# Graph attention layer followed by a top-two mixture-of-experts feed-forward

A Trainium2 kernel in Tile, and a series of changes to it. Each change is traced through the code, then its result is given.

The kernel normalises `x` in blocks of 512 tokens, transposes and projects them on TensorE, and uses a runtime flag to choose between a general attention body and one with separable weights. `finish_block` stores each block to `out`, and `route_block` picks two experts per token and writes one row per choice into per-expert lists in DRAM with indirect DMAs. The expert part then runs over tiles of `TT` = 351 listed rows: `fetch` loads rows and weights, `turn`, `up` and `down` compute, and `give` adds the weighted rows into `out` with accumulating indirect DMAs. `EARLY` full tiles are planned before the last attention round is finished, and the generator `ending` interleaves the finish of that round with them. Tile supplies the semaphores, `declare_no_dep` unlinks the list writes from one another, `after` puts each row load behind the writes in `listed`, and `fresh` empties `listed` around the branches.

## The inputs

The reference program's inputs, by name, type and shape:

~~~text
x: float32 [4096, 256]
adj: int32 [4096, 4096]
L0_gnn_W: float32 [4, 256, 64]
L0_gnn_a1: float32 [4, 64]
L0_gnn_a2: float32 [4, 64]
L0_gnn_Wr: float32 [256, 256]
L0_gnn_br: float32 [256]
L0_gnn_gamma: float32 [256]
L0_gnn_beta: float32 [256]
L0_ffn_Wg: float32 [256, 8]
L0_ffn_bg: float32 [8]
L0_ffn_W1: float32 [8, 256, 1024]
L0_ffn_b1: float32 [8, 1024]
L0_ffn_W2: float32 [8, 1024, 256]
L0_ffn_b2: float32 [8, 256]
~~~

## The kernel

This version passes the check below. Parts that the changes do not touch are left out, as marked.

~~~python
from contextlib import ExitStack
import concourse.bass as bass
import concourse.tile as tile
from concourse import bass_isa, mybir
from concourse._compat import with_exitstack
from concourse.bass import ts
from concourse.masks import make_identity
F32 = mybir.dt.float32
I32 = mybir.dt.int32
BF16 = mybir.dt.bfloat16
AF = mybir.ActivationFunctionType
OP = mybir.AluOpType
AX = mybir.AxisListType
PSUM = bass.MemoryType.PSUM
P = 128
EPS = 1e-5
SLOPE = 0.2
SPREAD = 40.0
BIG = 1e30
TINY = 1e-27
CH = 117
NCH = 3
TT = CH * NCH
LIST = 14 * TT
def over_partitions(vec, n):
    return bass.AP(tensor=vec.tensor, offset=vec.offset, ap=[[0, P], [1, n]])
@with_exitstack
def gat_then_moe(
    ctx: ExitStack,
    tc: tile.TileContext,
    x: bass.AP,
    adjT: bass.AP,
    W: bass.AP,
    a1: bass.AP,
    a2: bass.AP,
    Wr: bass.AP,
    br: bass.AP,
    gamma: bass.AP,
    beta: bass.AP,
    Wg: bass.AP,
    bg: bass.AP,
    W1: bass.AP,
    b1: bass.AP,
    W2: bass.AP,
    b2: bass.AP,
    out: bass.AP,
):
    nc = tc.nc
    N, D = x.shape
    H, _, K = W.shape
    E, _, F = W1.shape
    NT = N // P
    DC = D // P
    FC = F // P
    B = 512
    NB = N // B
    HB = 2
    R = HB * B
    NR = N // R
    EARLY = -(-(2 * (N - R) - E * (TT - 1)) // TT)
    LATE = (2 * N + E * (TT - 1)) // TT - EARLY
    SURE = 16
    KT = -(-N // TT)
    LAG = 6
    W_1, W_2, ID, FIRST, RW = D, D + 1, D + 2, D + 3, D + 4
    TB = B // P
    HK = H * K
    Q = 32
    const = ctx.enter_context(tc.tile_pool(name="const", bufs=1))
    small = ctx.enter_context(tc.tile_pool(name="small", bufs=3))
    ident = const.tile([P, P], F32)
    make_identity(nc, ident)
    lists = nc.dram_tensor("lists", [E * LIST, RW], F32, kind="Internal").ap()
    parts = nc.dram_tensor("parts", [H, N], F32, kind="Internal").ap()
    residual = nc.dram_tensor("residual", [N, D], F32, kind="Internal").ap()
    wg = const.tile([P, DC, Q], F32)
    nc.vector.memset(wg, 0.0)
    nc.scalar.dma_start(wg[:, :, :E], Wg.rearrange("(c p) e -> p c e", p=P))
    bgb = const.tile([P, E], F32)
    nc.scalar.dma_start(bgb, over_partitions(bg, E))
    def numbers(name, shape, pattern, base=0, step=0):
        t = const.tile(shape, F32, name=name)
        nc.gpsimd.iota(
            t, pattern=pattern, base=base, channel_multiplier=step,
            allow_small_or_imprecise_dtypes=True,
        )
        return t
    order = numbers("order", [P, E], [[-1, E]], base=E)
    token = numbers("token", [P, NT], [[P, NT]], step=1)
    filled = numbers("filled", [P, E], [[LIST, E]])
    starts = numbers("starts", [P, E], [[LIST, E]])
    ahead = numbers("ahead", [P, P], [[1, P]], step=-1)
    before = const.tile([P, P], BF16)
    nc.vector.tensor_scalar(before, ahead, 0.0, None, op0=OP.is_gt)
    all1 = const.tile([P, P], BF16)
    nc.vector.memset(all1, 1.0)
    steps = numbers("steps", [P, KT], [[TT, KT]])
    num = numbers("num", [P, LATE], [[1, LATE]])
    inside = numbers("inside", [CH, NCH], [[CH, NCH]], step=1)
    across = numbers("across", [P, CH], [[1, CH]])
    token16 = const.tile([P, 2], BF16)
    nc.vector.tensor_copy(token16, token[:, :2])
    others = const.tile([CH, E], F32)
    def rows_of(mat, b):
        return mat[ts(b, B), :].rearrange("(t p) d -> p t d", p=P)
    def rstd_of(var, n, part=1.0):
        v = small.tile([P, n], F32, tag="v", name="v")
        nc.vector.tensor_scalar(v, var, part, EPS, op0=OP.mult, op1=OP.add)
        s = small.tile([P, n], F32, tag="s", name="s")
        nc.scalar.activation(s, v, AF.Sqrt)
        r = small.tile([P, n], F32, tag="r", name="r")
        nc.vector.reciprocal(r, s)
        q = small.tile([P, n], F32, tag="q", name="q")
# ... lines 114 to 116 left out
        nc.vector.tensor_tensor(r, r, q, OP.mult)
        return r
    def mean_rstd(src):
        mv = small.tile([P, TB, 2], F32, tag="mv", name="mv")
        for t in range(TB):
            st = small.tile([P, 6], F32, tag="st", name="st")
            nc.vector.bn_stats(st, src[:, t, :])
            nc.vector.bn_aggr(mv[:, t, :], st)
        return mv, rstd_of(mv[:, :, 1], TB)
    def sums_of(name):
        return small.tile([P, TB], F32, tag=name, name=name)
    def spread(src, total, junk):
        off = sums_of("off")
        nc.vector.tensor_scalar(off, total, -1.0 / D, None, op0=OP.mult)
        square = sums_of("square")
        for t in range(TB):
            nc.scalar.activation(
                junk[:, t, :], src[:, t, :], AF.Square, bias=off[:, t : t + 1],
                accum_out=square[:, t : t + 1],
            )
        return off, square
    moe = ctx.enter_context(tc.tile_pool(name="moe", bufs=1))
    fin = ctx.enter_context(tc.tile_pool(name="fin", bufs=1))
    ps = ctx.enter_context(tc.tile_pool(name="ps", bufs=1, space=PSUM))
    gam = fin.tile([P, D], F32)
    bet = fin.tile([P, D], F32)
    hbar = fin.tile([P, H // 2], F32)
    home = [fin]
    def large(name):
        return home[0].tile([P, TB, D], F32, tag="large", name=name, bufs=3)
    def first_large(name):
        return fin.tile([P, TB, D], F32, tag="first", name=name, bufs=2)
    def loaded(name):
        return fin.tile([P, TB, D], F32, tag="loaded", name=name, bufs=2)
    def residuals(name):
        return fin.tile([P, TB, D], F32, tag="residual", name=name, bufs=1)
    def bank(shape, name):
        return ps.tile(shape, F32, tag="bank", name=name, bufs=3)
    tiny = fin.tile([P, 1], F32)
    nc.vector.memset(tiny, TINY)
    xr0 = moe.tile([CH, NCH, RW], F32)
    w10 = moe.tile([P, DC, F], F32)
    b1r = moe.tile([E * FC, P], F32)
    nc.gpsimd.dma_start(b1r, b1.rearrange("e (c p) -> (e c) p", p=P))
    b2r = moe.tile([E * DC, P], F32)
    nc.gpsimd.dma_start(b2r, b2.rearrange("e (c p) -> (e c) p", p=P))
    bT = moe.tile([P, FC + DC, E], F32)
    def turn_biases():
        pb = bank([P, E * FC + E * DC], "pb")
        nc.tensor.transpose(pb[:, : E * FC], b1r, ident[: E * FC, : E * FC])
        nc.tensor.transpose(pb[:, E * FC :], b2r, ident[: E * DC, : E * DC])
        nc.vector.tensor_copy(
            bT[:, :FC], pb[:, : E * FC].rearrange("p (e f) -> p f e", e=E)
        )
        nc.vector.tensor_copy(
            bT[:, FC:], pb[:, E * FC :].rearrange("p (e f) -> p f e", e=E)
        )
    plans = [moe]
    def moe_tile(name, shape, dtype=F32):
        return plans[0].tile(shape, dtype, name=name, bufs=1)
    def tables(tag, width):
        return {
            "expert": moe_tile(f"expert{tag}", [P, width]),
            "mark": moe_tile(f"mark{tag}", [P, width]),
            "own": moe_tile(f"own{tag}", [P, width, E]),
            "place": moe_tile(f"place{tag}", [P, width]),
            "rows": moe_tile(f"rows{tag}", [P, width]),
            "float": moe_tile(f"float{tag}", [P, 2, width]),
            "int": moe_tile(f"int{tag}", [P, 2, width], I32),
            "past": moe_tile(f"past{tag}", [P, width, E]),
            "upto": moe_tile(f"upto{tag}", [P, E]),
        }
    def whole(name, n, least):
        more = moe_tile(f"more{name}", [P, E, KT])
        less = moe_tile(f"less{name}", [P, E])
        nc.vector.tensor_scalar(less, n, least, None, op0=OP.subtract)
        nc.vector.tensor_tensor(
            more, less.unsqueeze(2).to_broadcast([P, E, KT]),
            steps.unsqueeze(1).to_broadcast([P, E, KT]), OP.is_gt,
        )
        tiles = moe_tile(f"tiles{name}", [P, E])
        nc.vector.tensor_reduce(tiles, more, AX.X, OP.add)
        return tiles
    def plan(t, width, n, tiles, used):
        wide = [P, width, E]
        upto, past, own, place = t["upto"], t["past"], t["own"], t["place"]
        nc.vector.tensor_copy(upto, tiles)
        for e in range(1, E):
            nc.vector.tensor_tensor(
                upto[:, e : e + 1], upto[:, e : e + 1], upto[:, e - 1 : e], OP.add
            )
        nc.vector.tensor_tensor(
            past, upto.unsqueeze(1).to_broadcast(wide),
            num[:, :width].unsqueeze(2).to_broadcast(wide), OP.is_le,
        )
        nc.vector.tensor_reduce(t["expert"], past, AX.X, OP.add)
        nc.vector.tensor_tensor(past, past, tiles.unsqueeze(1).to_broadcast(wide), OP.mult)
        nc.vector.tensor_reduce(place, past, AX.X, OP.add)
        nc.vector.tensor_tensor(place, num[:, :width], place, OP.subtract)
        nc.vector.tensor_scalar(
            t["mark"], t["expert"], -1.0, float(E), op0=OP.mult, op1=OP.add
        )
        nc.vector.tensor_tensor(
            own, t["mark"].unsqueeze(2).to_broadcast(wide),
            order.unsqueeze(1).to_broadcast(wide), OP.is_equal,
        )
        if used is not None:
            nc.vector.tensor_tensor(
                past, own, used.unsqueeze(1).to_broadcast(wide), OP.mult
            )
            nc.vector.tensor_reduce(t["rows"], past, AX.X, OP.add)
            nc.vector.tensor_tensor(place, place, t["rows"], OP.add)
        nc.vector.tensor_scalar(place, place, float(TT), None, op0=OP.mult)
        nc.vector.tensor_tensor(past, own, n.unsqueeze(1).to_broadcast(wide), OP.mult)
        nc.vector.tensor_reduce(t["rows"], past, AX.X, OP.add)
        nc.vector.tensor_tensor(t["rows"], t["rows"], place, OP.subtract)
        table = t["float"]
        nc.vector.tensor_scalar(table[:, 0], t["expert"], float(E - 1), None, op0=OP.min)
        nc.vector.scalar_tensor_tensor(
            table[:, 1], t["expert"], float(LIST), place, op0=OP.mult, op1=OP.add
        )
        nc.vector.tensor_scalar(
            table[:, 1], table[:, 1], filled[:, E - 1 :], None, op0=OP.min
        )
        nc.vector.tensor_copy(t["int"], table)
        return t
    early, rest = tables("e", EARLY), {}
    used = moe_tile("used", [P, E])
    count = moe_tile("count", [P, 1], I32)
    def plan_early():
        n = moe_tile("ne", [P, E])
        nc.vector.tensor_tensor(n, filled, starts, OP.subtract)
        tiles = whole("e", n, TT - 0.5)
        plan(early, EARLY, n, tiles, None)
        nc.vector.tensor_tensor(used, early["upto"], tiles, OP.subtract)
        nc.vector.tensor_scalar(used, used, -1.0, float(EARLY), op0=OP.mult, op1=OP.add)
        nc.vector.tensor_scalar(used, used, 0.0, None, op0=OP.max)
        nc.vector.tensor_tensor(used, used, tiles, OP.min)
    def plan_rest():
        plans[0] = work
        rest.update(tables("r", LATE))
        n = moe_tile("nr", [P, E])
        nc.vector.tensor_tensor(n, filled, starts, OP.subtract)
        left = moe_tile("left", [P, E])
        nc.vector.scalar_tensor_tensor(
            left, used, -float(TT), n, op0=OP.mult, op1=OP.add
        )
        tiles = whole("r", left, 0.0)
        plan(rest, LATE, n, tiles, used)
        nc.vector.tensor_copy(count, rest["upto"][:, E - 1 :])
        wide = [CH, LATE, E]
        spare = moe_tile("spare", [CH, LATE, NCH])
        nc.vector.tensor_copy(spare, inside[:, 0:1].unsqueeze(2).to_broadcast(spare.shape))
        theirs = moe_tile("theirs", [CH, LATE])
        nc.vector.tensor_tensor(
            rest["past"][:CH], rest["own"][:CH], others.unsqueeze(1).to_broadcast(wide), OP.mult
        )
        nc.vector.tensor_reduce(theirs, rest["past"][:CH], AX.X, OP.add)
        nc.vector.tensor_scalar(theirs, theirs, inside[:, 0:1], None, op0=OP.subtract)
        new = moe_tile("new", [CH, LATE])
        nc.vector.tensor_scalar(new, rest["place"][:CH], 0.0, None, op0=OP.is_equal)
        nc.vector.scalar_tensor_tensor(
            new, rest["expert"][:CH], float(E), new, op0=OP.is_lt, op1=OP.mult
        )
        nc.vector.tensor_tensor(theirs, theirs, new, OP.mult)
        nc.vector.tensor_tensor(spare[:, :, 0], spare[:, :, 0], theirs, OP.add)
        zeros = moe_tile("zeros", [CH, NCH * RW])
        nc.gpsimd.memset(zeros, 0.0)
        ends = moe_tile("ends", [1, E], I32)
        nc.vector.tensor_copy(ends, filled[0:1, :])
        for e in range(E):
            end = nc.values_load(
                ends[0:1, e : e + 1], engines=[mybir.EngineType.Pool],
                min_val=e * LIST, max_val=e * LIST + N,
                skip_runtime_bounds_check_because="a list holds each token at most once",
            )
            nc.gpsimd.dma_start(
                lists[bass.ds(end, TT), :].rearrange("(p c) d -> p (c d)", p=CH), zeros
            )
        rest["spare"] = spare
    listed = []
    def after(ins, other, reason):
        tc.add_manual_dep(
            ins, other.name,
            mybir.DependencyInfo(mybir.DependencyClass.Sync, mybir.DependencyReason.DATA),
            reason=reason,
        )
    why = "the table holds nothing else"
    def entry(t, row, i, top):
        return nc.values_load(
            t["int"][0:1, row, i : i + 1], engines=[mybir.EngineType.SP],
            min_val=0, max_val=top, skip_runtime_bounds_check_because=why,
        )
    def load_rows_of(t, i, xr):
        first = entry(t, 1, i, E * LIST - TT)
        ins = nc.sync.dma_start(
            xr, lists[bass.ds(first, TT), :].rearrange("(c p) d -> p c d", p=CH)
        ).ins
        for i in listed:
            after(ins, i, "rows of the tile")
    def load_first(t, i, w1):
        e = entry(t, 0, i, E - 1)
        nc.sync.dma_start(w1, W1[bass.ds(e, 1)].rearrange("o (c p) f -> p (o c) f", p=P))
    with ExitStack() as layer:
        gat = layer.enter_context(tc.tile_pool(name="gat", bufs=1))
        wall = gat.tile([P, DC, HK + 2 * H], F32)
        wr = gat.tile([P, DC, D], F32)
        brm = gat.tile([P, D], F32)
        ab = large("ab").rearrange("p t d -> p (t d)")[:, : 2 * HK]
        ab = ab.rearrange("p (s k) -> p s k", s=2)
        for c in range(DC):
# ... lines 328 to 337 left out
        for c in range(DC):
            pr = large("wa").rearrange("p t d -> p (t d)")[:, : 2 * HK]
            pr = pr.rearrange("p (s k) -> p s k", s=2)
            nc.vector.tensor_tensor(
                pr, wall[:, c : c + 1, :HK].to_broadcast([P, 2, HK]), ab, OP.mult
            )
            nc.vector.tensor_reduce(
                wall[:, c, HK:], pr.rearrange("p s (h k) -> p (s h) k", h=H), AX.X, OP.add
            )
        nc.vector.tensor_scalar(brm, brm, -1.0, None, op0=OP.add)
        sq = gat.tile([P, H], F32)
        nc.vector.tensor_tensor(sq, wall[:, 0, HK : HK + H], wall[:, 0, HK : HK + H], OP.mult)
        for c in range(1, DC):
            s2 = gat.tile([P, H], F32, name=f"s2{c}")
# ... lines 352 to 355 left out
        long = gat.tile([P, H], F32)
        nc.gpsimd.partition_all_reduce(long, sq, P, bass_isa.ReduceOp.add)
        limit = gat.tile([P, H], F32)
        nc.scalar.activation(limit, long, AF.Sqrt, scale=1.01 * D)
        wide = gat.tile([P, 1], F32)
        nc.vector.tensor_reduce(wide, limit, AX.X, OP.max)
        flag = gat.tile([P, 1], I32)
        nc.vector.tensor_scalar(flag, wide, 0.5 * SPREAD, None, op0=OP.is_gt)
        ha = gat.tile([P, NT, HK], F32)
        unit = gat.tile([P, NT, H, HB + 1], F32)
        nc.gpsimd.memset(unit, 0.0)
        sums = gat.tile([P, DC, NB], F32)
        eb = gat.tile([P, NT, H], F32)
        acc = [
            [
                ps.tile([P, B], F32, tag=f"acc{half}{i}", name=f"acc{half}{i}")
# ... lines 372 to 375 left out
        den = ps.tile([P, B], F32, tag="den")
        nc.vector.memset(den, 0.0)
        turned = {}
        def norm_block(b):
            xb = loaded("xb")
            nc.sync.dma_start(xb, rows_of(x, b))
            mv, r = mean_rstd(xb)
            pt = [bank([P, B], f"pt{c}") for c in range(DC)]
            for t in range(TB):
                xn = fin.tile([P, D], F32, tag="xn", name="xn", bufs=2)
                nc.vector.tensor_scalar(
                    xn, xb[:, t, :], mv[:, t, 0:1], r[:, t : t + 1],
                    op0=OP.subtract, op1=OP.mult,
                )
                for c in range(DC):
                    nc.tensor.transpose(pt[c][:, ts(t, P)], xn[:, ts(c, P)], ident)
            xT = (first_large if b < 2 else large)("xT")
            xT = xT.rearrange("p t d -> p (t d)").rearrange("p (c i) -> p c i", c=DC)
            for c in range(DC):
                nc.scalar.activation(
                    xT[:, c, :], pt[c], AF.Copy, accum_out=sums[:, c, b : b + 1]
                )
            turned[b] = xT
        def project_block(b, apart):
            xT = turned[b]
            sc = small.tile([P, TB, 2 * H], F32, tag="sc", name="sc")
# ... lines 402 to 443 left out
            part = small.tile([P, H, TB], F32, tag="part", name="part")
# ... lines 445 to 454 left out
            sp = small.tile([H * TB, P], F32, tag="sp", name="sp")
# ... lines 456 to 460 left out
        def load_rows(er, b, n):
            src = parts[:, b * B : (b + n) * B]
            nc.scalar.dma_start(
                er,
                bass.AP(
                    tensor=src.tensor, offset=src.offset, ap=[[0, P], [N, H], [1, n * B]]
                ),
            )
        def mean_of_h():
            xm = small.tile([P, DC], F32, tag="xm", name="xm", bufs=1)
            nc.vector.tensor_reduce(xm, sums, AX.X, OP.add)
            nc.vector.tensor_scalar(xm, xm, 1.0 / N, None, op0=OP.mult)
            pm = bank([P, H // 2], "pm")
            for i in range(H // 2):
                for c in range(DC):
                    nc.tensor.matmul(
                        pm[:, i : i + 1], wall[:, c, ts(i, P)], xm[:, c : c + 1],
                        start=(c == 0), stop=(c == DC - 1),
                    )
            nc.vector.tensor_scalar(hbar, pm, TINY, None, op0=OP.mult)
        def load_adj(pool, rows, j, n, bufs):
            at = pool.tile([P, n, len(rows)], I32, tag="adj", name="adj", bufs=bufs)
            nc.sync.dma_start(
                at,
                adjT[j * P : (j + n) * P, rows.start : rows.stop].rearrange(
                    "(t p) i -> p t i", p=P
                ),
            )
            return at
        last = [None]
        def queue(ins):
            if last[0] is not None:
                tc.add_manual_dep(
                    ins.ins, last[0],
                    mybir.DependencyInfo(
                        mybir.DependencyClass.NoSync, mybir.DependencyReason.DATA
                    ),
                    reason="the order of the tiles in TensorE",
                )
            last[0] = ins.ins.name
        def sum_rows(w, j, halves):
            for half in halves:
                for h in (1, 0, 3, 2):
                    queue(nc.tensor.matmul(
                        acc[half][h // 2][ts(h % 2, K), :], ha[:, j, ts(h, K)], w[half][h],
                        start=(j == 0), stop=(j == NT - 1),
                    ))
        def sum_weights(w, j, halves):
            for half in halves:
                for h in reversed(range(H)):
                    queue(nc.tensor.matmul(
                        den[h * Q : h * Q + HB, :],
                        unit[:, j, h, 1 - half : 1 - half + HB], w[half][h],
                        start=(j == 0 and half == 0), stop=(j == NT - 1 and half == HB - 1),
                    ))
        def attend(w, j, halves):
            for add in (sum_rows, sum_weights) if j % 2 == 0 else (sum_weights, sum_rows):
                add(w, j, halves)
        def route_block(b, y, total, junk):
# ... lines 520 to 523 left out
            xe = fin.tile([P, TB, RW], F32, tag="xe", name="xe", bufs=2)
# ... lines 525 to 544 left out
            lT = small.tile([P, P], F32, tag="lT", name="lT", bufs=1)
# ... lines 546 to 549 left out
            lg = small.tile(full, F32, tag="lg", name="lg")
# ... lines 551 to 554 left out
            oh = small.tile([P, 2, TB, E], F32, tag="oh", name="oh")
            m = small.tile([P, 2, TB], F32, tag="mm", name="mm")
            for k in range(2):
# ... lines 558 to 563 left out
                f = small.tile([P, TB], F32, tag="first", name="first")
# ... lines 565 to 573 left out
            d = small.tile([P, TB], F32, tag="d", name="d")
            nc.vector.tensor_tensor(d, m[:, 1, :], m[:, 0, :], OP.subtract)
            p2 = small.tile([P, TB], F32, tag="p2", name="p2")
            nc.scalar.activation(p2, d, AF.Exp)
            p1 = small.tile([P, TB], F32, tag="p1", name="p1")
# ... lines 579 to 582 left out
            nc.vector.scalar_tensor_tensor(
                xe[:, :, ID], p1, 0.0, token[:, ts(b, TB)], op0=OP.mult, op1=OP.add
            )
            yield
            on = small.tile([P, TB + 1, E], BF16, tag="on", name="on")
            nc.vector.tensor_tensor(on[:, :TB], oh[:, 0], oh[:, 1], OP.add)
            nc.vector.memset(on[:, TB], 0.0)
            pk = bank([P, TB + 1, E], "pk")
            nc.tensor.matmul(pk, before, on, start=True, stop=False)
            for t in range(TB):
                nc.tensor.matmul(
                    pk[:, t + 1 :, :], all1,
                    on[:, t : t + 1, :].to_broadcast([P, TB - t, E]),
                    start=False, stop=(t == TB - 1),
                )
            rank = small.tile(full, F32, tag="rank", name="rank")
            nc.vector.tensor_tensor(
                rank, pk[:, :TB], filled.unsqueeze(1).to_broadcast(full), OP.add
            )
            nc.vector.tensor_tensor(filled, filled, pk[:, TB], OP.add)
            nc.vector.tensor_tensor(
                oh, oh, rank.unsqueeze(1).to_broadcast([P, 2, TB, E]), OP.mult
            )
            pos = small.tile([P, 2, TB], F32, tag="pos", name="pos")
            nc.vector.tensor_reduce(pos, oh, AX.X, OP.add)
            at = small.tile([P, 2, TB], I32, tag="at", name="at")
            nc.vector.tensor_copy(at, pos)
            if b == 0:
                missed = small.tile([P, 2, E], F32, tag="missed", name="missed", bufs=1)
                nc.vector.tensor_tensor(
                    missed, rank[:, :2], starts.unsqueeze(1).to_broadcast([P, 2, E]),
                    OP.subtract,
                )
                nc.vector.scalar_tensor_tensor(
                    missed, on[:, :2], -BIG, missed, op0=OP.mult, op1=OP.add
                )
                nc.vector.tensor_tensor(
                    missed, token[:, :2].unsqueeze(2).to_broadcast([P, 2, E]), missed,
                    OP.subtract,
                )
                po = bank([CH, E], "po")
                hit = home[0].tile([P, 2, E, CH], BF16, tag="large", name="hit", bufs=3)
                for t in range(2):
                    nc.vector.tensor_tensor(
                        hit[:, t], across.unsqueeze(1).to_broadcast([P, E, CH]),
                        missed[:, t].unsqueeze(2).to_broadcast([P, E, CH]), OP.is_equal,
                    )
                for e in range(E):
                    for t in range(2):
                        nc.tensor.matmul(
                            po[:, e : e + 1], hit[:, t, e, :], token16[:, t : t + 1],
                            start=(t == 0), stop=(t == 1),
                        )
                nc.vector.tensor_copy(others, po)
            for t in range(TB):
                for k in range(2):
                    ins = nc.gpsimd.indirect_dma_start(
                        lists, bass.IndirectOffsetOnAxis(ap=at[:, k, t : t + 1], axis=0),
                        xe[:, t, :], None,
                    ).ins
                    for i in listed:
                        tc.declare_no_dep(ins, i.name, reason="other places of the lists")
                    listed.append(ins)
        def finish_blocks(a):
            u = fin.tile([P, HB, H // 2, B], F32, tag="u", name="u", bufs=1)
            ud = fin.tile([P, B], F32, tag="ud", name="ud", bufs=1)
            for half in range(HB):
                for i in range(H // 2):
                    nc.scalar.activation(
                        u[:, half, i], acc[half][i], AF.Identity, bias=hbar[:, i : i + 1]
                    )
            nc.scalar.activation(ud, den, AF.Identity, bias=tiny)
            yield
            pd = bank([P, TB, H, Q], "pd")
            for t in range(TB):
                nc.tensor.transpose(
                    pd[:, t].rearrange("p h q -> p (h q)"), ud[:, ts(t, P)], ident
                )
            z = small.tile([P, TB, H, HB], F32, tag="z", name="z")
            nc.vector.reciprocal(z, pd[:, :, :, :HB])
            yield
            for half in range(HB):
                yield from finish_block(a * HB + half, u[:, half], z[:, :, :, half])
        def finish_block(b, u, z):
            xb = loaded("xf")
            nc.sync.dma_start(xb, rows_of(x, b))
            nc.gpsimd.tensor_tensor(
                xb, xb, bet.unsqueeze(1).to_broadcast([P, TB, D]), OP.add
            )
            rb = residuals("rb")
            nc.sync.dma_start(rb, rows_of(residual, b))
            y = large("y")
            for t in range(TB):
                if t % 2 == 0:
                    pt = bank([P, 2, HK], "ptr")
                for i in range(H // 2):
                    nc.tensor.transpose(pt[:, t % 2, ts(i, P)], u[:, i, ts(t, P)], ident)
# ... lines 680 to 684 left out
                if t % 2:
                    yield
            m = large("m")
            nc.scalar.activation(m, y, AF.Relu, scale=-1.0)
            nc.scalar.activation(m, m, AF.Exp, scale=-1.0)
# ... lines 690 to 708 left out
                    y[:, t, :], y[:, t, :], r[:, t : t + 1], xb[:, t, :],
                    op0=OP.mult, op1=OP.add, accum_out=total[:, t : t + 1],
                )
            nc.gpsimd.dma_start(rows_of(out, b), y)
            yield from route_block(b, y, total, m)
        def first_tile():
            plan_early()
            load_rows_of(early, 0, xr0)
            load_first(early, 0, w10)
        def fresh():
            last[0] = None
            listed.clear()
        norm_block(0)
        norm_block(1)
        turn_biases()
        general = nc.values_load(
            flag[0:1, 0:1], min_val=0, max_val=1,
            skip_runtime_bounds_check_because="a comparison gives 0 or 1",
        )
        fresh()
        with tc.If(general > 0) as chosen:
            with tc.tile_pool(name="gen", bufs=2) as work:
                home[0] = work
                full = [P, H, B]
                for b in range(NB):
# ... lines 734 to 737 left out
                for b in range(NB):
                    mine = range(b * B, (b + 1) * B)
                    rows = work.tile(full, F32, tag="er", name="er", bufs=1)
                    load_rows(rows, b, 1)
                    top = work.tile(full, F32, tag="top", name="top", bufs=1)
                    nc.vector.memset(top, -BIG)
                    for j in range(NT):
                        if j % TB == 0:
                            at = load_adj(work, mine, j, TB, 2)
                        off = work.tile([P, B], F32, tag="off", name="off")
                        nc.vector.tensor_scalar(
                            off, at[:, j % TB, :], 0.0, -BIG, op0=OP.is_le, op1=OP.mult
                        )
                        for h in range(H):
# ... lines 752 to 755 left out
                    mx = work.tile(full, F32, tag="mx", name="mx", bufs=1)
                    nc.gpsimd.partition_all_reduce(mx, top, P, bass_isa.ReduceOp.max)
                    nc.vector.tensor_tensor(mx, mx, rows, OP.add)
                    nc.vector.scalar_tensor_tensor(
                        mx, mx, SLOPE, mx, op0=OP.mult, op1=OP.max
                    )
                    for j in range(NT):
                        if j % TB == 0:
                            at = load_adj(work, mine, j, TB, 2)
                        off = work.tile([P, B], F32, tag="off", name="off")
                        nc.vector.tensor_scalar(
                            off, at[:, j % TB, :], 0.0, -BIG, op0=OP.is_le, op1=OP.mult
                        )
                        w = work.tile(full, F32, tag="w", name="w", bufs=3)
                        for h in range(H):
                            nc.vector.tensor_scalar(
                                w[:, h, :], rows[:, h, :], eb[:, j, h : h + 1], None,
                                op0=OP.add,
                            )
                        nc.vector.scalar_tensor_tensor(
                            w, w, SLOPE, w, op0=OP.mult, op1=OP.max
                        )
                        nc.vector.tensor_tensor(w, w, mx, OP.subtract)
                        nc.vector.tensor_tensor(
                            w, w, off.unsqueeze(1).to_broadcast(full), OP.add
                        )
                        nc.scalar.activation(w, w, AF.Exp)
# ... lines 783 to 785 left out
                            pass
                first_tile()
                home[0] = fin
        fresh()
        with chosen.Else():
            with tc.tile_pool(name="sep", bufs=2) as work:
                def load_mask(a, j):
                    at = load_adj(work, range(a * R, (a + 1) * R), j, 1, 3)
                    am = work.tile([P, R], BF16, tag="am", name="am", bufs=3)
                    nc.scalar.activation(am, at[:, 0], AF.Relu)
                    nc.scalar.activation(am, am, AF.Sign)
                    return am
                def rows_parts():
                    return work.tile([P, H, R], F32, tag="er", name="er", bufs=2)
                def weigh(er, am, j, halves):
                    here = slice(halves[0] * B, (halves[-1] + 1) * B)
                    w = [[] for half in range(HB)]
                    for h in range(H):
                        wh = work.tile([P, R], F32, tag="w", name="w", bufs=10)
                        nc.vector.scalar_tensor_tensor(
                            wh[:, here], er[:, h, here], eb[:, j, h : h + 1], am[:, here],
                            op0=OP.max, op1=OP.mult,
                        )
                        for half in range(HB):
                            w[half].append(wh[:, ts(half, B)])
                    return w
                both = list(range(HB))
                project_block(0, True)
# ... lines 814 to 847 left out
    work = ctx.enter_context(tc.tile_pool(name="ffn", bufs=2))
    early_rows = [xr0]
    def fetch(t, i):
        if t is early:
            xr = early_rows[i]
        else:
            xr = work.tile([CH, NCH, RW], F32, tag="xr", name="xr")
            load_rows_of(t, i, xr)
        if t is early and i == 0:
            w1 = w10
        else:
            w1 = work.tile([P, DC, F], F32, tag="w1", name="w1")
            load_first(t, i, w1)
        e = entry(t, 0, i, E - 1)
        w2 = work.tile([P, FC, D], F32, tag="w2", name="w2")
        nc.sync.dma_start(w2, W2[bass.ds(e, 1)].rearrange("o (c p) d -> p (o c) d", p=P))
        spread = [P, FC + DC, E]
        bo = work.tile(spread, F32, tag="bo", name="bo")
        nc.vector.tensor_tensor(
            bo, bT, t["own"][:, i, :].unsqueeze(1).to_broadcast(spread), OP.mult
        )
        bias = work.tile([P, FC + DC], F32, tag="bias", name="bias", bufs=3)
        nc.vector.tensor_reduce(bias, bo, AX.X, OP.add)
        ids = work.tile([CH, NCH], I32, tag="ids", name="ids", bufs=EARLY + LAG)
        if t is early:
            nc.vector.tensor_copy(ids, xr[:, :, ID])
        else:
            no = work.tile([CH, NCH], F32, tag="no", name="no")
            nc.vector.scalar_tensor_tensor(
                no, inside, t["rows"][:CH, i : i + 1], t["spare"][:, i, :],
                op0=OP.is_ge, op1=OP.mult,
            )
            nc.vector.tensor_tensor(ids, no, xr[:, :, ID], OP.add)
        mark = t["mark"][:CH, i : i + 1]
        one = work.tile([CH, NCH], F32, tag="one", name="one")
        nc.vector.scalar_tensor_tensor(
            one, xr[:, :, FIRST], mark, xr[:, :, W_1], op0=OP.is_equal, op1=OP.mult
        )
        share = work.tile([CH, NCH], F32, tag="share", name="share", bufs=EARLY + LAG)
        nc.vector.scalar_tensor_tensor(
            share, xr[:, :, FIRST], mark, xr[:, :, W_2], op0=OP.not_equal, op1=OP.mult
        )
        nc.vector.tensor_tensor(share, share, one, OP.add)
        return xr, w1, w2, bias, ids, share, out[: N - R] if t is early else out
    def turn(job):
        xr = job[0]
        xT = work.tile([P, DC, TT], F32, tag="xT", name="xT")
        for c in range(DC):
            pt = bank([P, TT], "pt")
            for k in range(NCH):
                nc.tensor.transpose(
                    pt[:, ts(k, CH)], xr[:, k, ts(c, P)], ident[:CH, :CH]
                )
            if c % 2 == 0:
                nc.scalar.copy(xT[:, c, :], pt)
            else:
                nc.vector.tensor_copy(xT[:, c, :], pt)
        return xT
    turns = [0]
    def up(job, xT, meanwhile=lambda: None):
        hT = work.tile([P, FC, TT], F32, tag="hT", name="hT")
        for f in range(FC):
            ph = ps.tile([P, TT], F32, tag=("acc00", "acc01", "acc10")[turns[0] % 3], name="ph")
            turns[0] += 1
            for c in range(DC):
                nc.tensor.matmul(
                    ph, job[1][:, c, ts(f, P)], xT[:, c, :],
                    start=(c == 0), stop=(c == DC - 1),
                )
            nc.scalar.activation(hT[:, f, :], ph, AF.Gelu, bias=job[3][:, f : f + 1])
            if f == 0:
                meanwhile()
        return hT
    def down(job, hT):
        yT = work.tile([P, DC, TT], F32, tag="yT", name="yT")
        for c in range(DC):
            py = ps.tile([P, TT], F32, tag=("acc11", "den")[c % 2], name="py")
            for f in range(FC):
                nc.tensor.matmul(
                    py, job[2][:, f, ts(c, P)], hT[:, f, :],
                    start=(f == 0), stop=(f == FC - 1),
                )
            nc.vector.tensor_scalar(
                yT[:, c, :], py, job[3][:, FC + c : FC + c + 1], None, op0=OP.add
            )
        return yT
    def scatter(job, o, k):
        nc.gpsimd.indirect_dma_start(
            job[6], bass.IndirectOffsetOnAxis(ap=job[4][:, k : k + 1], axis=0),
            o[:, k, :], None, compute_op=OP.add,
        )
    def give(job, yT):
        o = work.tile([CH, NCH, D], F32, tag="o", name="o", bufs=LAG)
        for k in range(NCH):
            po = bank([CH, D], "po")
            for c in range(DC):
                nc.tensor.transpose(po[:, ts(c, P)], yT[:, c, ts(k, CH)], ident)
            nc.vector.tensor_scalar(
                o[:, k, :], po, job[5][:, k : k + 1], None, op0=OP.mult
            )
            scatter(job, o, k)
    def down_and_give(job, hT, b2s):
        o = work.tile([CH, NCH, D], F32, tag="o", name="o", bufs=LAG)
        for k in range(NCH):
            po = bank([CH, D], "po")
            for f in range(FC):
                nc.tensor.matmul(
                    po, hT[:, f, ts(k, CH)], job[2][:, f, :],
                    start=(f == 0), stop=(f == FC - 1),
                )
            nc.vector.scalar_tensor_tensor(
                o[:, k, :], po, job[5][:, k : k + 1], b2s[:, k, :],
                op0=OP.mult, op1=OP.add,
            )
            scatter(job, o, k)
    fresh()
    ending = finish_blocks(NR - 1)
    next(ending)
    done = [False]
    def between():
        for _ in range(2):
            if not done[0] and next(ending, "end") == "end":
                done[0] = True
                plan_rest()
    todo = [(early, i) for i in range(EARLY)] + [(rest, i) for i in range(SURE)]
    b2b = work.tile([CH, D], F32, bufs=1)
    b2s = work.tile([CH, NCH, D], F32, bufs=1)
    job = fetch(*todo[0])
    for i in range(1, EARLY):
        xr = work.tile([CH, NCH, RW], F32, tag="early", name="early", bufs=EARLY - 1)
        load_rows_of(early, i, xr)
        early_rows.append(xr)
    xT = turn(job)
    made = None
    for i in range(len(todo)):
        final = i + 1 == len(todo)
        if not final:
            nxt = fetch(*todo[i + 1])
        if i == EARLY + 2:
            e = entry(rest, 0, SURE - 1, E - 1)
            nc.sync.dma_start(b2b, b2[bass.ds(e, 1)].to_broadcast([CH, D]))
        hT = up(job, xT, (lambda: give(*made)) if made else (lambda: None))
        between()
        if final:
            for k in range(NCH):
                nc.vector.tensor_scalar(
                    b2s[:, k, :], b2b, job[5][:, k : k + 1], None, op0=OP.mult
                )
            down_and_give(job, hT, b2s)
        else:
            xT = turn(nxt)
            made = (job, down(job, hT))
# ... lines 1000 to 1010 left out
_INS = [
# ... lines 1012 to 1015 left out
def kernel(**inputs):
# ... lines 1017 to 1021 left out
    for name in _INS:
# ... lines 1023 to 1025 left out
        args.append(
            nc.dram_tensor(f"in_{name}", a.shape, mybir.dt.from_np(a.dtype), kind="ExternalInput").ap()
        )
    args.append(nc.dram_tensor("out_0", inputs["x"].shape, F32, kind="ExternalOutput").ap())
# ... lines 1030 to 1034 left out
~~~

## The check

Each version is built for the chip and then run in the instruction-level simulator with its race detector on. The run must end, and the outputs must be finite and agree with the reference within bounds. A version can fail by a data race (a PSUM bank conflict among them), a semaphore race, a deadlock, NaN or inf, wrong values, a read of memory that it has not written, or a refusal by the build. The simulator fills memory that was never written with NaN and refuses most reads of bytes that still belong to an earlier tile. Tile gives a tile its slot at its first write; tiles of one tag take their slots in the order in which the code first writes them, while other ready work may be reordered; a deadlock over slots is found when the kernel is built.

## Change 1, to the kernel above

~~~diff
--- before.py
+++ after.py
@@ -18,7 +18,7 @@
 SPREAD = 40.0
 BIG = 1e30
 TINY = 1e-27
-CH = 117
+CH = 110
 NCH = 3
 TT = CH * NCH
 LIST = 14 * TT
@@ -59,7 +59,7 @@
     NR = N // R
     EARLY = -(-(2 * (N - R) - E * (TT - 1)) // TT)
     LATE = (2 * N + E * (TT - 1)) // TT - EARLY
-    SURE = 16
+    SURE = 17
     KT = -(-N // TT)
     LAG = 6
     W_1, W_2, ID, FIRST, RW = D, D + 1, D + 2, D + 3, D + 4
@@ -294,6 +294,7 @@
                 lists[bass.ds(end, TT), :].rearrange("(p c) d -> p (c d)", p=CH), zeros
             )
         rest["spare"] = spare
+    stored = []
     listed = []
     def after(ins, other, reason):
         tc.add_manual_dep(
@@ -868,7 +869,7 @@
         )
         bias = work.tile([P, FC + DC], F32, tag="bias", name="bias", bufs=3)
         nc.vector.tensor_reduce(bias, bo, AX.X, OP.add)
-        ids = work.tile([CH, NCH], I32, tag="ids", name="ids", bufs=EARLY + LAG)
+        ids = work.tile([CH, NCH], I32, tag="ids", name="ids", bufs=LAG + 2)
         if t is early:
             nc.vector.tensor_copy(ids, xr[:, :, ID])
         else:
@@ -883,12 +884,12 @@
         nc.vector.scalar_tensor_tensor(
             one, xr[:, :, FIRST], mark, xr[:, :, W_1], op0=OP.is_equal, op1=OP.mult
         )
-        share = work.tile([CH, NCH], F32, tag="share", name="share", bufs=EARLY + LAG)
+        share = work.tile([CH, NCH], F32, tag="share", name="share", bufs=LAG + 2)
         nc.vector.scalar_tensor_tensor(
             share, xr[:, :, FIRST], mark, xr[:, :, W_2], op0=OP.not_equal, op1=OP.mult
         )
         nc.vector.tensor_tensor(share, share, one, OP.add)
-        return xr, w1, w2, bias, ids, share, out[: N - R] if t is early else out
+        return xr, w1, w2, bias, ids, share
     def turn(job):
         xr = job[0]
         xT = work.tile([P, DC, TT], F32, tag="xT", name="xT")
@@ -933,7 +934,7 @@
         return yT
     def scatter(job, o, k):
         nc.gpsimd.indirect_dma_start(
-            job[6], bass.IndirectOffsetOnAxis(ap=job[4][:, k : k + 1], axis=0),
+            out, bass.IndirectOffsetOnAxis(ap=job[4][:, k : k + 1], axis=0),
             o[:, k, :], None, compute_op=OP.add,
         )
     def give(job, yT):
~~~

This change shrinks a tile to 330 rows, sets `SURE` to 17, gives `ids` and `share` `LAG + 2` buffers, and makes every scatter name all of `out`. Two things are to be checked: whether `ids` and `share` slots free without a cycle when early scatters are ordered against `finish_block`'s stores, and whether `EARLY`, `SURE` and `LIST` at the new size cover each listed row exactly once.

`scatter` now names all of `out`, so Tile orders it against each `nc.gpsimd.dma_start(rows_of(out, b), y)`, the later-written instruction behind the earlier. Iteration i writes `fetch` of tile i+1, then `up`, in which `give(*made)` scatters tile i−1, then `between()` with its stores. At the `fetch` of tile j only j−2, j−1 and j are unscattered: 3 of `LAG + 2` = 8 slots of `ids` and of `share`. Tile j reuses the slot of j−8, scattered in iteration j−7, before the `fetch` in iteration j−1. All these waits point back in code order, so no cycle closes.

`TT` is 330. Full tiles number floor(n/330) per expert, together at least (2(N−R) − 329E)/330, whose ceiling is `EARLY`. The late plan adds `used` to `place` and takes ceil(left/330) tiles, at most `LATE` in all. Those of the 17 past the count have no `own` entry and read zeros, adding shares of 0. `LIST` = 4620 holds N rows plus 330 zeros up to N = 4290; 14·351 did up to N = 4563, and no multiple of `R` = 1024, as N is, lies between.

Verdict: it passes the check.

Result: the version passed the check.

## Change 2, to the kernel above

~~~diff
--- before.py
+++ after.py
@@ -18,7 +18,7 @@
 SPREAD = 40.0
 BIG = 1e30
 TINY = 1e-27
-CH = 117
+CH = 110
 NCH = 3
 TT = CH * NCH
 LIST = 14 * TT
@@ -59,7 +59,7 @@
     NR = N // R
     EARLY = -(-(2 * (N - R) - E * (TT - 1)) // TT)
     LATE = (2 * N + E * (TT - 1)) // TT - EARLY
-    SURE = 16
+    SURE = 17
     KT = -(-N // TT)
     LAG = 6
     W_1, W_2, ID, FIRST, RW = D, D + 1, D + 2, D + 3, D + 4
@@ -309,11 +309,9 @@
         )
     def load_rows_of(t, i, xr):
         first = entry(t, 1, i, E * LIST - TT)
-        ins = nc.sync.dma_start(
+        nc.sync.dma_start(
             xr, lists[bass.ds(first, TT), :].rearrange("(c p) d -> p c d", p=CH)
-        ).ins
-        for i in listed:
-            after(ins, i, "rows of the tile")
+        )
     def load_first(t, i, w1):
         e = entry(t, 0, i, E - 1)
         nc.sync.dma_start(w1, W1[bass.ds(e, 1)].rearrange("o (c p) f -> p (o c) f", p=P))
~~~

This change shrinks a tile to 330 rows, sets `SURE` to 17, and drops the manual dependencies that `load_rows_of` put on the instructions in `listed`. Two things are to be checked: whether each read of `lists` still waits for every `indirect_dma_start` whose rows it takes, given the `declare_no_dep` calls in `route_block`, and whether `EARLY`, `LATE` and `SURE` fit the lists at the new tile size.

Every `indirect_dma_start` in `route_block` names all of `lists`, and `load_rows_of` reads `lists[bass.ds(first, TT), :]` at an offset held in a register. In Tile's access history that read overlaps each of the writes. `tc.declare_no_dep(ins, i.name, ...)` pairs one list write with an earlier one; no pair contains a read. The read-after-write edges therefore stand, the same kind of edge that puts late reads behind the `zeros` writes, which never enter `listed`. A read after the branches also follows the whole `If`/`Else`, which is scheduled as a unit.

`TT` becomes 3 · 110 = 330. Late tiles number the sum of ceil(left/330), at most (2N + 329E)//330 − `EARLY`, which is `LATE`; early ones are full by the matching lower bound in `EARLY`. A late tile past the count gets `expert` = E and an empty `own`, starts at `filled[:, E - 1 :]` and reads only zeros, so 17 unconditional tiles take no row twice. `LIST` − `TT` = 4290 leaves room for N tokens per list: the old 4563 did, and no multiple of `R` = 1024, as N is, lies between.

Verdict: it passes the check.

Result: the version passed the check.

## Change 3, to the kernel above

~~~diff
--- before.py
+++ after.py
@@ -786,7 +786,7 @@
                             pass
                 first_tile()
                 home[0] = fin
-        fresh()
+        last[0] = None
         with chosen.Else():
             with tc.tile_pool(name="sep", bufs=2) as work:
                 def load_mask(a, j):
~~~

This change replaces the `fresh()` call before `chosen.Else()` with a reset of `last[0]` alone, so `listed` keeps its entries there. Two things are to be checked: whether every instruction that `load_rows_of` waits for through `listed` runs on the branch that is taken, and whether the `declare_no_dep` calls of `route_block` in that branch name only writes they may be unordered with.

`first_tile` plans from `filled`, which `route_block` raises, so the `If` body puts its list writes into `listed`, `TB` · 2 = 8 per block, before its `first_tile()`. `last[0] = None` leaves them there. `fetch` reads `xr0` after the join whichever body ran, so the `Else` body has to fill it through `load_rows_of(early, 0, xr0)` too. There `for i in listed:` gives the load a Sync dependency on every `If` write beside its own.

The `If` body runs only when `general > 0`, the `Else` body only when it does not. The load depends on each `If` write, and those writes belong to the other body of the same `If`/`Else`, which Tile schedules as one unit. The load cannot start, `xr0` stays unfilled, the `Else` body cannot end, and `fetch(*todo[0])` with every tile behind it waits on that body.

At the second place, `declare_no_dep` now also names `If` writes. Two writes of opposite bodies never run together, so that loses no order; the unmeetable wait leaves the build without a schedule.

Verdict: it deadlocks.

Result: the version deadlocked.

~~~text
DeadlockException: Deadlock detected!
  line 1030, in kernel: with tile.TileContext(nc) as tc:
~~~

## Change 4, on top of change 1

~~~diff
--- before.py
+++ after.py
@@ -98,8 +98,11 @@
     num = numbers("num", [P, LATE], [[1, LATE]])
     inside = numbers("inside", [CH, NCH], [[CH, NCH]], step=1)
     across = numbers("across", [P, CH], [[1, CH]])
-    token16 = const.tile([P, 2], BF16)
-    nc.vector.tensor_copy(token16, token[:, :2])
+    token16 = const.tile([P, TB, 2], BF16)
+    nc.vector.tensor_copy(token16[:, :, 0], token[:, :1].to_broadcast([P, TB]))
+    nc.vector.tensor_scalar(
+        token16[:, :, 1], token[:, :TB], token[:, :1], None, op0=OP.subtract
+    )
     others = const.tile([CH, E], F32)
     def rows_of(mat, b):
         return mat[ts(b, B), :].rearrange("(t p) d -> p t d", p=P)
@@ -265,8 +268,7 @@
         plan(rest, LATE, n, tiles, used)
         nc.vector.tensor_copy(count, rest["upto"][:, E - 1 :])
         wide = [CH, LATE, E]
-        spare = moe_tile("spare", [CH, LATE, NCH])
-        nc.vector.tensor_copy(spare, inside[:, 0:1].unsqueeze(2).to_broadcast(spare.shape))
+        spare = moe_tile("spare", [CH, LATE])
         theirs = moe_tile("theirs", [CH, LATE])
         nc.vector.tensor_tensor(
             rest["past"][:CH], rest["own"][:CH], others.unsqueeze(1).to_broadcast(wide), OP.mult
@@ -279,7 +281,7 @@
             new, rest["expert"][:CH], float(E), new, op0=OP.is_lt, op1=OP.mult
         )
         nc.vector.tensor_tensor(theirs, theirs, new, OP.mult)
-        nc.vector.tensor_tensor(spare[:, :, 0], spare[:, :, 0], theirs, OP.add)
+        nc.vector.tensor_scalar(spare, theirs, inside[:, 0:1], None, op0=OP.add)
         zeros = moe_tile("zeros", [CH, NCH * RW])
         nc.gpsimd.memset(zeros, 0.0)
         ends = moe_tile("ends", [1, E], I32)
@@ -609,32 +611,37 @@
             at = small.tile([P, 2, TB], I32, tag="at", name="at")
             nc.vector.tensor_copy(at, pos)
             if b == 0:
-                missed = small.tile([P, 2, E], F32, tag="missed", name="missed", bufs=1)
+                each = [P, TB, E]
+                missed = small.tile(each, F32, tag="missed", name="missed", bufs=1)
                 nc.vector.tensor_tensor(
-                    missed, rank[:, :2], starts.unsqueeze(1).to_broadcast([P, 2, E]),
+                    missed, rank, starts.unsqueeze(1).to_broadcast(each), OP.subtract
+                )
+                nc.vector.scalar_tensor_tensor(
+                    missed, on[:, :TB], -BIG, missed, op0=OP.mult, op1=OP.add
+                )
+                nc.vector.tensor_tensor(
+                    missed, token[:, :TB].unsqueeze(2).to_broadcast(each), missed,
                     OP.subtract,
                 )
-                nc.vector.scalar_tensor_tensor(
-                    missed, on[:, :2], -BIG, missed, op0=OP.mult, op1=OP.add
-                )
-                nc.vector.tensor_tensor(
-                    missed, token[:, :2].unsqueeze(2).to_broadcast([P, 2, E]), missed,
-                    OP.subtract,
-                )
-                po = bank([CH, E], "po")
-                hit = home[0].tile([P, 2, E, CH], BF16, tag="large", name="hit", bufs=3)
-                for t in range(2):
+                po = bank([CH, E, 2], "po")
+                hits = []
+                for t in range(TB):
+                    if t % 2 == 0:
+                        hit = home[0].tile(
+                            [P, 2, E, CH], BF16, tag="large", name="hit", bufs=3
+                        )
                     nc.vector.tensor_tensor(
-                        hit[:, t], across.unsqueeze(1).to_broadcast([P, E, CH]),
+                        hit[:, t % 2], across.unsqueeze(1).to_broadcast([P, E, CH]),
                         missed[:, t].unsqueeze(2).to_broadcast([P, E, CH]), OP.is_equal,
                     )
+                    hits.append(hit[:, t % 2])
                 for e in range(E):
-                    for t in range(2):
+                    for t in range(TB):
                         nc.tensor.matmul(
-                            po[:, e : e + 1], hit[:, t, e, :], token16[:, t : t + 1],
-                            start=(t == 0), stop=(t == 1),
+                            po[:, e], hits[t][:, e, :], token16[:, t],
+                            start=(t == 0), stop=(t == TB - 1),
                         )
-                nc.vector.tensor_copy(others, po)
+                nc.vector.tensor_reduce(others, po, AX.X, OP.add)
             for t in range(TB):
                 for k in range(2):
                     ins = nc.gpsimd.indirect_dma_start(
@@ -716,9 +723,6 @@
             plan_early()
             load_rows_of(early, 0, xr0)
             load_first(early, 0, w10)
-        def fresh():
-            last[0] = None
-            listed.clear()
         norm_block(0)
         norm_block(1)
         turn_biases()
@@ -726,7 +730,7 @@
             flag[0:1, 0:1], min_val=0, max_val=1,
             skip_runtime_bounds_check_because="a comparison gives 0 or 1",
         )
-        fresh()
+        last[0] = None
         with tc.If(general > 0) as chosen:
             with tc.tile_pool(name="gen", bufs=2) as work:
                 home[0] = work
@@ -787,7 +791,7 @@
                             pass
                 first_tile()
                 home[0] = fin
-        fresh()
+        last[0] = None
         with chosen.Else():
             with tc.tile_pool(name="sep", bufs=2) as work:
                 def load_mask(a, j):
@@ -875,7 +879,8 @@
         else:
             no = work.tile([CH, NCH], F32, tag="no", name="no")
             nc.vector.scalar_tensor_tensor(
-                no, inside, t["rows"][:CH, i : i + 1], t["spare"][:, i, :],
+                no, inside, t["rows"][:CH, i : i + 1],
+                t["spare"][:, i : i + 1].to_broadcast([CH, NCH]),
                 op0=OP.is_ge, op1=OP.mult,
             )
             nc.vector.tensor_tensor(ids, no, xr[:, :, ID], OP.add)
@@ -932,11 +937,19 @@
                 yT[:, c, :], py, job[3][:, FC + c : FC + c + 1], None, op0=OP.add
             )
         return yT
+    given = [[], []]
     def scatter(job, o, k):
-        nc.gpsimd.indirect_dma_start(
+        if k == 0:
+            given[:] = [given[1], []]
+        ins = nc.gpsimd.indirect_dma_start(
             out, bass.IndirectOffsetOnAxis(ap=job[4][:, k : k + 1], axis=0),
             o[:, k, :], None, compute_op=OP.add,
-        )
+        ).ins
+        for i in given[1]:
+            tc.declare_no_dep(ins, i.name, reason="other rows of the result")
+        for i in given[0] + stored:
+            after(ins, i, "rows of the tile ahead")
+        given[1].append(ins)
     def give(job, yT):
         o = work.tile([CH, NCH, D], F32, tag="o", name="o", bufs=LAG)
         for k in range(NCH):
@@ -961,7 +974,6 @@
                 op0=OP.mult, op1=OP.add,
             )
             scatter(job, o, k)
-    fresh()
     ending = finish_blocks(NR - 1)
     next(ending)
     done = [False]
~~~

This change draws spare tokens from `TB` tiles, removes `fresh` while keeping `listed`, and gives `scatter` explicit dependencies through `given` and `stored`. Two things are to be checked: whether every entry of `listed` that `load_rows_of` waits for lies on the path executed, and whether all three scatters of a tile follow the stores to `out` whose rows they add to, given what `stored` holds.

With `fresh` gone, nothing empties `listed`. Both bodies run `route_block` before planning from `filled`, and each block appends 8 writes. After the join, `for i in range(1, EARLY):` calls `load_rows_of(early, i, xr)`, whose `for i in listed:` adds a Sync dependency on the writes of both bodies.

Only one body executes. The row load inside `Else` waits for the skipped `If` writes. The wait cannot be met: a deadlock.

At the second place, `nc.gpsimd.dma_start(rows_of(out, b), y)` discards its instruction, so it adds nothing to `stored`; Tile's own edges still put scatters behind stores, as both name `out`. A second fault remains: scatters of one tile are unlinked while `spare` gives a partition's padding one id in all three columns, an unordered accumulate. That shows only in a run, and the deadlock is found at the build.

Verdict: it deadlocks.

Result: the version deadlocked.

~~~text
DeadlockException: Deadlock detected!
  line 1043, in kernel: with tile.TileContext(nc) as tc:
~~~

## Change 5, on top of change 2

~~~diff
--- before.py
+++ after.py
@@ -294,13 +294,6 @@
                 lists[bass.ds(end, TT), :].rearrange("(p c) d -> p (c d)", p=CH), zeros
             )
         rest["spare"] = spare
-    listed = []
-    def after(ins, other, reason):
-        tc.add_manual_dep(
-            ins, other.name,
-            mybir.DependencyInfo(mybir.DependencyClass.Sync, mybir.DependencyReason.DATA),
-            reason=reason,
-        )
     why = "the table holds nothing else"
     def entry(t, row, i, top):
         return nc.values_load(
@@ -634,13 +627,10 @@
                 nc.vector.tensor_copy(others, po)
             for t in range(TB):
                 for k in range(2):
-                    ins = nc.gpsimd.indirect_dma_start(
+                    nc.gpsimd.indirect_dma_start(
                         lists, bass.IndirectOffsetOnAxis(ap=at[:, k, t : t + 1], axis=0),
                         xe[:, t, :], None,
-                    ).ins
-                    for i in listed:
-                        tc.declare_no_dep(ins, i.name, reason="other places of the lists")
-                    listed.append(ins)
+                    )
         def finish_blocks(a):
             u = fin.tile([P, HB, H // 2, B], F32, tag="u", name="u", bufs=1)
             ud = fin.tile([P, B], F32, tag="ud", name="ud", bufs=1)
@@ -713,9 +703,6 @@
             plan_early()
             load_rows_of(early, 0, xr0)
             load_first(early, 0, w10)
-        def fresh():
-            last[0] = None
-            listed.clear()
         norm_block(0)
         norm_block(1)
         turn_biases()
@@ -723,7 +710,7 @@
             flag[0:1, 0:1], min_val=0, max_val=1,
             skip_runtime_bounds_check_because="a comparison gives 0 or 1",
         )
-        fresh()
+        last[0] = None
         with tc.If(general > 0) as chosen:
             with tc.tile_pool(name="gen", bufs=2) as work:
                 home[0] = work
@@ -784,7 +771,7 @@
                             pass
                 first_tile()
                 home[0] = fin
-        fresh()
+        last[0] = None
         with chosen.Else():
             with tc.tile_pool(name="sep", bufs=2) as work:
                 def load_mask(a, j):
@@ -886,7 +873,7 @@
             share, xr[:, :, FIRST], mark, xr[:, :, W_2], op0=OP.not_equal, op1=OP.mult
         )
         nc.vector.tensor_tensor(share, share, one, OP.add)
-        return xr, w1, w2, bias, ids, share, out[: N - R] if t is early else out
+        return xr, w1, w2, bias, ids, share
     def turn(job):
         xr = job[0]
         xT = work.tile([P, DC, TT], F32, tag="xT", name="xT")
@@ -931,7 +918,7 @@
         return yT
     def scatter(job, o, k):
         nc.gpsimd.indirect_dma_start(
-            job[6], bass.IndirectOffsetOnAxis(ap=job[4][:, k : k + 1], axis=0),
+            out, bass.IndirectOffsetOnAxis(ap=job[4][:, k : k + 1], axis=0),
             o[:, k, :], None, compute_op=OP.add,
         )
     def give(job, yT):
@@ -958,7 +945,6 @@
                 op0=OP.mult, op1=OP.add,
             )
             scatter(job, o, k)
-    fresh()
     ending = finish_blocks(NR - 1)
     next(ending)
     done = [False]
~~~

This change removes `listed`, `after`, `fresh` and the `declare_no_dep` calls, leaves the order of the writes to `lists` to Tile, and makes every scatter name all of `out`. Two things are to be checked: whether `load_rows_of` is ordered behind every write to `lists` that it reads, and whether early scatters into `out` and the stores of `finish_block` can be ordered without a cycle over slots.

Each `indirect_dma_start` of `route_block` names all of `lists`, and no `declare_no_dep` exempts it, so Tile orders every list write behind the one before. `load_rows_of` reads `lists` at a register offset, which overlaps all of them, so it waits for the last write and through the chain for each earlier one. Such a wait is for the full increment of 16, which per the Trainium skill's page "DMA: Bandwidth & Descriptors" means that all data has landed. Writes inside a branch precede a read after the join, since the `If` blocks are units.

A store of `finish_block` written by `between()` in iteration i follows the scatters of tiles up to i−1 and precedes those of tile i, which `give(*made)` writes in iteration i+1. Both name `out`, so each waits only for earlier-written ones. At the `fetch` of tile j, tiles j−2, j−1 and j hold `ids` and `share`: 3 of `EARLY + LAG` slots. Each `o` is filled and scattered inside one `give` or `down_and_give`, with 6 slots. Every dependency and slot wait points back in code order, so no circle exists.

Verdict: it passes the check.

Result: the version passed the check.

## Change 6, on top of change 1

~~~diff
--- before.py
+++ after.py
@@ -98,8 +98,11 @@
     num = numbers("num", [P, LATE], [[1, LATE]])
     inside = numbers("inside", [CH, NCH], [[CH, NCH]], step=1)
     across = numbers("across", [P, CH], [[1, CH]])
-    token16 = const.tile([P, 2], BF16)
-    nc.vector.tensor_copy(token16, token[:, :2])
+    token16 = const.tile([P, TB, 2], BF16)
+    nc.vector.tensor_copy(token16[:, :, 0], token[:, :1].to_broadcast([P, TB]))
+    nc.vector.tensor_scalar(
+        token16[:, :, 1], token[:, :TB], token[:, :1], None, op0=OP.subtract
+    )
     others = const.tile([CH, E], F32)
     def rows_of(mat, b):
         return mat[ts(b, B), :].rearrange("(t p) d -> p t d", p=P)
@@ -265,8 +268,7 @@
         plan(rest, LATE, n, tiles, used)
         nc.vector.tensor_copy(count, rest["upto"][:, E - 1 :])
         wide = [CH, LATE, E]
-        spare = moe_tile("spare", [CH, LATE, NCH])
-        nc.vector.tensor_copy(spare, inside[:, 0:1].unsqueeze(2).to_broadcast(spare.shape))
+        spare = moe_tile("spare", [CH, LATE])
         theirs = moe_tile("theirs", [CH, LATE])
         nc.vector.tensor_tensor(
             rest["past"][:CH], rest["own"][:CH], others.unsqueeze(1).to_broadcast(wide), OP.mult
@@ -279,7 +281,7 @@
             new, rest["expert"][:CH], float(E), new, op0=OP.is_lt, op1=OP.mult
         )
         nc.vector.tensor_tensor(theirs, theirs, new, OP.mult)
-        nc.vector.tensor_tensor(spare[:, :, 0], spare[:, :, 0], theirs, OP.add)
+        nc.vector.tensor_scalar(spare, theirs, inside[:, 0:1], None, op0=OP.add)
         zeros = moe_tile("zeros", [CH, NCH * RW])
         nc.gpsimd.memset(zeros, 0.0)
         ends = moe_tile("ends", [1, E], I32)
@@ -609,32 +611,37 @@
             at = small.tile([P, 2, TB], I32, tag="at", name="at")
             nc.vector.tensor_copy(at, pos)
             if b == 0:
-                missed = small.tile([P, 2, E], F32, tag="missed", name="missed", bufs=1)
+                each = [P, TB, E]
+                missed = small.tile(each, F32, tag="missed", name="missed", bufs=1)
                 nc.vector.tensor_tensor(
-                    missed, rank[:, :2], starts.unsqueeze(1).to_broadcast([P, 2, E]),
+                    missed, rank, starts.unsqueeze(1).to_broadcast(each), OP.subtract
+                )
+                nc.vector.scalar_tensor_tensor(
+                    missed, on[:, :TB], -BIG, missed, op0=OP.mult, op1=OP.add
+                )
+                nc.vector.tensor_tensor(
+                    missed, token[:, :TB].unsqueeze(2).to_broadcast(each), missed,
                     OP.subtract,
                 )
-                nc.vector.scalar_tensor_tensor(
-                    missed, on[:, :2], -BIG, missed, op0=OP.mult, op1=OP.add
-                )
-                nc.vector.tensor_tensor(
-                    missed, token[:, :2].unsqueeze(2).to_broadcast([P, 2, E]), missed,
-                    OP.subtract,
-                )
-                po = bank([CH, E], "po")
-                hit = home[0].tile([P, 2, E, CH], BF16, tag="large", name="hit", bufs=3)
-                for t in range(2):
+                po = bank([CH, E, 2], "po")
+                hits = []
+                for t in range(TB):
+                    if t % 2 == 0:
+                        hit = home[0].tile(
+                            [P, 2, E, CH], BF16, tag="large", name="hit", bufs=3
+                        )
                     nc.vector.tensor_tensor(
-                        hit[:, t], across.unsqueeze(1).to_broadcast([P, E, CH]),
+                        hit[:, t % 2], across.unsqueeze(1).to_broadcast([P, E, CH]),
                         missed[:, t].unsqueeze(2).to_broadcast([P, E, CH]), OP.is_equal,
                     )
+                    hits.append(hit[:, t % 2])
                 for e in range(E):
-                    for t in range(2):
+                    for t in range(TB):
                         nc.tensor.matmul(
-                            po[:, e : e + 1], hit[:, t, e, :], token16[:, t : t + 1],
-                            start=(t == 0), stop=(t == 1),
+                            po[:, e], hits[t][:, e, :], token16[:, t],
+                            start=(t == 0), stop=(t == TB - 1),
                         )
-                nc.vector.tensor_copy(others, po)
+                nc.vector.tensor_reduce(others, po, AX.X, OP.add)
             for t in range(TB):
                 for k in range(2):
                     ins = nc.gpsimd.indirect_dma_start(
@@ -710,7 +717,7 @@
                     y[:, t, :], y[:, t, :], r[:, t : t + 1], xb[:, t, :],
                     op0=OP.mult, op1=OP.add, accum_out=total[:, t : t + 1],
                 )
-            nc.gpsimd.dma_start(rows_of(out, b), y)
+            stored.append(nc.gpsimd.dma_start(rows_of(out, b), y).ins)
             yield from route_block(b, y, total, m)
         def first_tile():
             plan_early()
@@ -718,6 +725,7 @@
             load_first(early, 0, w10)
         def fresh():
             last[0] = None
+            stored.clear()
             listed.clear()
         norm_block(0)
         norm_block(1)
@@ -875,7 +883,8 @@
         else:
             no = work.tile([CH, NCH], F32, tag="no", name="no")
             nc.vector.scalar_tensor_tensor(
-                no, inside, t["rows"][:CH, i : i + 1], t["spare"][:, i, :],
+                no, inside, t["rows"][:CH, i : i + 1],
+                t["spare"][:, i : i + 1].to_broadcast([CH, NCH]),
                 op0=OP.is_ge, op1=OP.mult,
             )
             nc.vector.tensor_tensor(ids, no, xr[:, :, ID], OP.add)
@@ -932,11 +941,19 @@
                 yT[:, c, :], py, job[3][:, FC + c : FC + c + 1], None, op0=OP.add
             )
         return yT
+    given = [[], []]
     def scatter(job, o, k):
-        nc.gpsimd.indirect_dma_start(
+        if k == 0:
+            given[:] = [given[1], []]
+        ins = nc.gpsimd.indirect_dma_start(
             out, bass.IndirectOffsetOnAxis(ap=job[4][:, k : k + 1], axis=0),
             o[:, k, :], None, compute_op=OP.add,
-        )
+        ).ins
+        for i in given[1]:
+            tc.declare_no_dep(ins, i.name, reason="other rows of the result")
+        for i in given[0] + stored:
+            after(ins, i, "rows of the tile ahead")
+        given[1].append(ins)
     def give(job, yT):
         o = work.tile([CH, NCH, D], F32, tag="o", name="o", bufs=LAG)
         for k in range(NCH):
~~~

This change draws spare tokens from `TB` tiles, records stores to `out` in `stored`, and unlinks a tile's three scatters from one another while ordering them behind `given[0]` and `stored`. Two things are to be checked: whether those unlinked scatters, padding rows included, can lose no addition to `out`, and whether `given` and `stored` order each scatter behind every earlier write of its rows.

`scatter` calls `tc.declare_no_dep` against `given[1]`, the earlier scatters of the same tile, so k = 1 does not wait for k = 0. Both carry `compute_op=OP.add` and name all of `out`. Padding rows take `t["spare"][:, i : i + 1].to_broadcast([CH, NCH])`: one id per partition for all three columns. In a tile with fewer than 110 listed rows, a padding partition therefore has the same id in columns 0 and 1.

The first scatter writes that row and the second reads it. The Trainium skill's page "DMA: Bandwidth & Descriptors" says that an accumulate reads its destination and writes it later, with nothing holding the bytes, and that sharing a queue gives no order. The read of `out` races with the write. Padding has a share of 0 and ids outside the tile's own tokens, so a chip would write back the same value; only the simulator's rule is broken.

`given[0]` holds the previous tile's three scatters and `stored` the stores since `fresh()`; `after` places each scatter behind both. The race lies within one tile.

Verdict: it fails with a data race.

Result: the version failed with a data race.

~~~text
RaceCondition: Single-core race (core 0)
READ(out_0) without proper synchronization with prior op WRITE(out_0) that updates DMASW6_49 to 272, but this READ only waited on DMASW6_49 >= 256. Both are SDMA packets (numbered per (queue, engine) ring, over the whole run, in the order their producers registered them): prior is packet #134 on SWDGE queue 0 (qPoolDynamic) engine 1; current is packet #135 on SWDGE queue 0 (qPoolDynamic) engine 1: same ring (engine 1), but no packet from #134 up to (not including) #135 carries DMB, and a bit on the later packet itself orders nothing before it. Remedy: DMB on the earlier packet (or one between  [cut]
[cut]
~~~
